# A change to a kernel

A Trainium2 kernel in raw Bass. Each change is traced through the code before it is run; then its result is given, and at the end why.

## The inputs

From the reference program:

~~~python
kernel_name = 'mk_seq_preln_d1_jaxref_r4_762ed8'
~~~

The reference program's inputs, by name, type and shape:

~~~text
L0_attn_x: float32 [8, 512, 256]
L0_attn_fWin: float32 [256, 1160]
L0_attn_fconvw: float32 [4, 1, 640]
L0_attn_fconvb: float32 [640]
L0_attn_fdtb: float32 [8]
L0_attn_fAlog: float32 [8]
L0_attn_fD: float32 [8]
L0_attn_fnormw: float32 [512]
L0_attn_fWout: float32 [512, 256]
L0_attn_bWin: float32 [256, 1160]
L0_attn_bconvw: float32 [4, 1, 640]
L0_attn_bconvb: float32 [640]
L0_attn_bdtb: float32 [8]
L0_attn_bAlog: float32 [8]
L0_attn_bD: float32 [8]
L0_attn_bnormw: float32 [512]
L0_attn_bWout: float32 [512, 256]
L0_attn_Wo: float32 [512, 256]
L0_attn_bo: float32 [256]
L0_ffn_W: float32 [256, 256]
L0_ffn_b: float32 [256]
L0_ffn_V_r: float32 [256, 32]
L0_ffn_C: float32 [256, 32]
~~~

## The kernel

This version passes the check below. Parts that the changes do not touch are left out, as marked.

~~~python
from contextlib import ExitStack
import concourse.bass as bass
from concourse import mybir
F32 = mybir.dt.float32
F32R = mybir.dt.float32r
BF16 = mybir.dt.bfloat16
ALU = mybir.AluOpType
ACT = mybir.ActivationFunctionType
P = 128
NB, T, D = 8, 512, 256
DI, NS, NH, HP = 512, 64, 8, 64
KW = 4
DPROJ = 2 * DI + 2 * NS + NH
Q = 128
NC = T // Q
KD = D // P
KI = DI // P
RANK = 32
EPS = 1e-5
A_FLOOR = -105.0
FAR = -32768.0
PIECES = 3
COLS = [2 * DI] + [DI + P * t for t in range(KI)] + [P * t for t in range(KI)]
NCONV = 1 + KI
NT = len(COLS)
ORDER = [list(range(NC)), list(reversed(range(NC)))]
BC = ["h0", "h1", "p0", "h2", "h3", "p1", "h4", "h5", "p2", "h6", "h7", "p3"]
WEIGHTS = [f"w{n}" for n in range(2 * KI + 1)]
TOK0, TOK1 = ([f"{d}{n}" for n in ("bt", "x0", "x1", "x2", "x3", "g", "s0", "s1")] for d in range(2))
FFN = ["t0", "t1", "f0", "f1", "t2", "t3", "f2", "f3"]
START = ["a0", "a1", "dtm", "dtt", "0S"] + WEIGHTS[0:KI] + ["0ST"] + WEIGHTS[KI:] + TOK0 + ["0s2", "1S", "1ST"]
LOOP = (TOK1 + ["0ss", "a0", "a1", "1s2", "0o0", "dtm", "0o1", "dtt", "0S", "0ST"]
        + TOK0 + ["1ss", "0s2", "1S", "1o0", "1o1", "1ST"] + FFN)
LAST = TOK1 + ["0ss", "1s2", "0o0", "0o1", "1ss", "1o0", "1o1"] + FFN
assert len(START) % 2 == 0 and len(LOOP) % 2 == 0
def misc_use(phase, it, name):
    if phase == "start":
# ... lines 38 to 44 left out
def build(nc, x, consts, selcol, win, convw, convb, dtb, alog, dskip, normw, woutT, wo, bo, ffT, ffb, vrT, cT, out):
    with ExitStack() as ctx:
        def sb(name, shape, dt=F32):
            return ctx.enter_context(nc.sbuf_tensor(name, shape, dt))
        def sem(name):
            return ctx.enter_context(nc.semaphore(name))
# ... lines 51 to 74 left out
        xin = sb("xin", [P, NC, D])
# ... lines 76 to 83 left out
        NCH = NC * NH
# ... lines 85 to 89 left out
        ss = sb("ss", [P, 2, NC])
# ... lines 91 to 112 left out
        sz = sb("sz", [P, 2, KI, T])
# ... lines 114 to 123 left out
        yg = sb("yg", [P, 2, KI, T])
# ... lines 125 to 127 left out
        NW = DPROJ - NH
# ... lines 129 to 136 left out
        def banks(name, n):
            return [ctx.enter_context(nc.psum_tensor(f"{name}{i}", [P, T], F32)) for i in range(n)]
        pj, sbk, py, mi = banks("pj", 2), banks("sbk", 2), banks("py", 2), banks("mi", 2)
# ... lines 140 to 143 left out
        py_full, py_free = ring("py")
# ... lines 145 to 169 left out
        def alone(eng):
            eng.sem_inc(passed, 1)
        block = ctx.enter_context(nc.Block())
        @block.sync
        def _(sp):
# ... lines 175 to 203 left out
            def copy_c(b, d):
                sp.wait_ge(bc_ready, 2 * b + d + 1)
                for dst in (cc[0:NS, d, :], cc[NS:P, d, :], cz[0:NS, :]):
                    sp.dma_start(dst, bcm[NS:P, d, :]).then_inc(cc_loaded[d], 16)
            def store(phase, it, b, c):
                bank, used = misc_use(phase, it, f"f{c}")
                sp.wait_ge(mi_free[bank], used + 2)
                alone(sp)
                sp.dma_start(out[b, Q * c:Q * c + Q, :], ot[:, c, :]).then_inc(out_stored, 16)
            copy_c(0, 0)
            copy_c(0, 1)
            with sp.Fori(0, NB - 1) as it:
                sp.wait_ge(xres_ready, it + 1)
                alone(sp)
                sp.dma_start(xin[:], x[it + 1].rearrange("(c p) d -> p c d", p=P)).then_inc(x_loaded, 16)
                copy_c(it + 1, 0)
                store("loop", it, it, 0)
                store("loop", it, it, 1)
                copy_c(it + 1, 1)
                store("loop", it, it, 2)
                store("loop", it, it, 3)
            for c in range(NC):
                store("last", 0, NB - 1, c)
            sp.wait_ge(out_stored, 16 * NC * NB + 1)
        @block.tensor
        def _(pe):
            def misc(phase, it, name):
                bank, used = misc_use(phase, it, name)
                pe.wait_ge(mi_free[bank], used + 1)
                return mi[bank], mi_full[bank]
            def fold_weights(uses):
                for n in uses:
                    ps, full = misc("start", 0, f"w{n}")
                    if n < 2 * KI:
                        d, t = divmod(n, KI)
                        for m in range(KD):
                            mm = pe.matmul(ps[:, 0:D], raw_woutT[:, 2 * d + m, P * t:P * t + P], raw_wo[:, 2 * d + m, :],
                                           start=(m == 0), stop=(m == KD - 1))
                    else:
                        for k in range(KD):
                            mm = pe.matmul(ps[:, D * k:D * k + D], raw_vrT[:, P * k:P * k + P], raw_cT, start=True, stop=True)
                    mm.then_inc(full, 1)
            def norm_transposed(phase, it, b):
                pe.wait_ge(xn_ready, NC * b + NC)
                for k in range(KD):
                    ps, full = misc(phase, it, f"a{k}")
                    for c in range(NC):
                        mm = pe.transpose(ps[:, Q * c:Q * c + Q], xn[:, c, P * k:P * k + P], ident)
                    mm.then_inc(full, 1)
            def released(phase, it, name):
                bank, used = misc_use(phase, it, name)
                pe.wait_ge(mi_free[bank], used + 2)
            def wait_xnt(phase, it):
                for k in range(KD):
                    released(phase, it, f"a{k}")
            def three_passes(ps, hi, lo):
                for k in range(KD):
                    pe.matmul(ps[:], hi(k), xnt_hi[:, k, :], start=(k == 0), stop=False)
                    pe.matmul(ps[:], hi(k), xnt_lo[:, k, :], start=False, stop=False)
                    mm = pe.matmul(ps[:], lo(k), xnt_hi[:, k, :], start=False, stop=(k == KD - 1))
                return mm
            def project(b, d, t):
                bank, used = pj_use(b, d, t)
                pe.wait_ge(pj_free[bank], used + 1)
                c0 = COLS[t]
                three_passes(pj[bank], lambda k: w_hi[:, d, k, c0:c0 + P],
                             lambda k: w_lo[:, d, k, c0:c0 + P]).then_inc(pj_full[bank], 1)
            def dt_project(phase, it):
                ps, full = misc(phase, it, "dtm")
                three_passes(ps, lambda k: wdt_hi[:, k, :], lambda k: wdt_lo[:, k, :]).then_inc(full, 1)
            def dt_transposed(phase, it):
                released(phase, it, "dtm")
                ps, full = misc(phase, it, "dtt")
                alone(pe)
                for c in range(NC):
                    mm = pe.transpose(ps[:, 2 * NH * c:2 * NH * (c + 1)], dt_t[:, Q * c:Q * c + Q], ident[0:2 * NH, 0:2 * NH])
                mm.then_inc(full, 1)
            def sums(phase, it, b, d):
                pe.wait_ge(al_ready, 2 * b + d + 1)
                ps, full = misc(phase, it, f"{d}S")
                av = al[:, d].rearrange("p c h -> p (c h)")
                pe.matmul(ps[:, 0:NCH], tri[d], av, start=True, stop=True)
                pe.matmul(ps[:, NCH:2 * NCH], ones, av, start=True, stop=True).then_inc(full, 1)
            def s_transposed(phase, it, b, d):
                pe.wait_ge(spc_ready, 2 * b + d + 1)
                ps, full = misc(phase, it, f"{d}ST")
                alone(pe)
                pb = ps[:, 0:T // 2].bitcast(BF16)
                for c in range(NC):
                    mm = pe.transpose(pb[:, Q * c:Q * c + Q], spc[:, c, :], identb[:])
                mm.then_inc(full, 1)
            def spread(b, d, name):
                bank, used = sb_use(b, d, name)
                pe.wait_ge(sb_free[bank], used + 1)
                n = int(name[1])
                w = sel[:, n, :] if name[0] == "h" else selp[:, 2 * n:2 * n + 2, :]
                mm = pe.matmul(sbk[bank][:], w, st_bf[:, d, :], start=True, stop=(name[0] == "p"))
                if name[0] == "h":
                    mm = pe.matmul(sbk[bank][:], identb[:], hide[:, d, :].unsqueeze(1).broadcast_to([P, NC, Q]),
                                   start=False, stop=True)
                mm.then_inc(sb_full[bank], 1)
# ... lines 305 to 309 left out
            def x_tokens(phase, it, d, j):
                ps, full = misc(phase, it, f"{d}x{j}")
                c = ORDER[d][j]
                for t in range(KI):
                    mm = pe.transpose(ps[:, P * t:P * t + P], xs[:, d, t, Q * c:Q * c + Q], ident)
                mm.then_inc(full, 1)
            def scores(phase, it, b, d):
                pe.wait_ge(cc_loaded[d], 48 * (b + 1))
                ps, full = misc(phase, it, f"{d}g")
                for c in range(NC):
                    mm = pe.matmul(ps[:, Q * c:Q * c + Q], bcm[:, d, Q * c:Q * c + Q], cz[:, Q * c:Q * c + Q],
                                   start=True, stop=True)
                mm.then_inc(full, 1)
            def state(phase, it, b, d, j):
                u = 2 * b + d
                if j == 0:
                    released(phase, it, f"{d}bt")
                pe.wait_ge(xw_ready, (NC - 1) * u + j + 1)
                ps, full = misc(phase, it, f"{d}s{j}")
                heads = xw[:, j, :].rearrange("p (r e q) -> p e r q", e=2, q=HP)
                for half in range(2):
                    mm = pe.matmul(ps[NS * half:NS * half + NS, 0:DI // 2].rearrange("p (r q) -> p r q", q=HP),
                                   btok[:, ORDER[d][j], :], heads[:, half], start=True, stop=True, skip_group_check=True)
                mm.then_inc(full, 1)
# ... lines 334 to 351 left out
            def squares(phase, it, b, d):
                pe.wait_ge(sqsum_ready, 2 * b + d + 1)
                ps, full = misc(phase, it, f"{d}ss")
                for c in range(NC):
                    mm = pe.matmul(ps[:, c:c + 1], sqsum[:, Q * c:Q * c + Q], ones[:, 0:1], start=True, stop=True)
                mm.then_inc(full, 1)
            def mix(phase, it, b, d, half):
                if half == 0:
                    pe.wait_ge(yg_ready, KI * (2 * b + d + 1))
                ps, full = misc(phase, it, f"{d}o{half}")
                for i in range(2):
                    c = 2 * half + i
                    for t in range(KI):
                        mm = pe.matmul(ps[:, D * i:D * i + D], yg[:, d, t, Q * c:Q * c + Q], wc[:, d, t, :],
                                       start=(t == 0), stop=(t == KI - 1))
                mm.then_inc(full, 1)
            def norm2_transposed(phase, it, b, c):
                pe.wait_ge(xn2_ready, NC * b + c + 1)
                ps, full = misc(phase, it, f"t{c}")
                for k in range(KD):
                    mm = pe.transpose(ps[:, P * k:P * k + P], xn2[:, c, P * k:P * k + P], ident)
                mm.then_inc(full, 1)
            def feed(phase, it, c):
                released(phase, it, f"t{c}")
                ps, full = misc(phase, it, f"f{c}")
                for k in range(KD):
                    mm = pe.matmul(ps[:, 0:D], xn2t[:, c % 2, k, :], wff[:, k, :], start=(k == 0), stop=(k == KD - 1))
                mm.then_inc(full, 1)
            def scan_start(phase, it, b, d):
                pe.wait_ge(bc_ready, 2 * b + d + 1)
                b_tokens(phase, it, d)
                pe.wait_ge(xs_ready, KI * (2 * b + d + 1))
                x_tokens(phase, it, d, 0)
                x_tokens(phase, it, d, 1)
                project(b, d, NT - 2)
                x_tokens(phase, it, d, 2)
                x_tokens(phase, it, d, 3)
                project(b, d, NT - 1)
                if d == 0:
                    released(phase, it, "0ST")
                spread(b, d, "h0")
                spread(b, d, "h1")
                scores(phase, it, b, d)
                spread(b, d, "p0")
            def reversed_scan(phase, it, b, nxt):
                more = phase == "loop"
                scan_start(phase, it, b, 1)
                spread(b, 1, "h2")
                state(phase, it, b, 1, 0)
                spread(b, 1, "h3")
                state(phase, it, b, 1, 1)
                squares(phase, it, b, 0)
                spread(b, 1, "p1")
                if more:
                    norm_transposed(phase, it, nxt)
                spread(b, 1, "h4")
                state(phase, it, b, 1, 2)
                mix(phase, it, b, 0, 0)
                if more:
                    wait_xnt(phase, it)
                    dt_project(phase, it)
                    project(nxt, 0, 0)
                outputs(phase, it, b, 1, 0)
                mix(phase, it, b, 0, 1)
                spread(b, 1, "h5")
                spread(b, 1, "p2")
                if more:
                    project(nxt, 0, 1)
                    dt_transposed(phase, it)
                outputs(phase, it, b, 1, 1)
                spread(b, 1, "h6")
                spread(b, 1, "h7")
                if more:
                    project(nxt, 0, 2)
                spread(b, 1, "p3")
                outputs(phase, it, b, 1, 2)
                if more:
                    project(nxt, 0, 3)
                    project(nxt, 0, 4)
                outputs(phase, it, b, 1, 3)
                if more:
                    project(nxt, 0, 5)
                    sums(phase, it, nxt, 0)
                    project(nxt, 0, 6)
                    s_transposed(phase, it, nxt, 0)
            def forward_scan(phase, it, b, last):
                more = phase == "loop"
                scan_start(phase, it, b, 0)
                project(b, 1, 0)
                spread(b, 0, "h2")
                state(phase, it, b, 0, 0)
                spread(b, 0, "h3")
                state(phase, it, b, 0, 1)
                if more:
                    squares(phase, it, last, 1)
                spread(b, 0, "p1")
                spread(b, 0, "h4")
                state(phase, it, b, 0, 2)
                sums(phase, it, b, 1)
                if more:
                    mix(phase, it, last, 1, 0)
                project(b, 1, 1)
                if more:
                    mix(phase, it, last, 1, 1)
                outputs(phase, it, b, 0, 0)
                spread(b, 0, "h5")
                spread(b, 0, "p2")
                s_transposed(phase, it, b, 1)
                outputs(phase, it, b, 0, 1)
                project(b, 1, 2)
                spread(b, 0, "h6")
                spread(b, 0, "h7")
                if more:
                    norm2_transposed(phase, it, last, 0)
                    norm2_transposed(phase, it, last, 1)
                spread(b, 0, "p3")
                project(b, 1, 3)
                outputs(phase, it, b, 0, 2)
                if more:
                    feed(phase, it, 0)
                    feed(phase, it, 1)
# ... lines 473 to 479 left out
                    feed(phase, it, 2)
                    feed(phase, it, 3)
                project(b, 1, 6)
                released(phase, it, "1ST")
            pe.wait_ge(c_loaded, 16 * 4)
            norm_transposed("start", 0, 0)
            wait_xnt("start", 0)
# ... lines 487 to 496 left out
            fold_weights(range(KI))
            s_transposed("start", 0, 0, 0)
            fold_weights(range(KI, 2 * KI + 1))
            pe.wait_ge(w_lo_ready[1], KD)
            forward_scan("start", 0, 0, None)
            with pe.Fori(0, NB - 1) as it:
                reversed_scan("loop", it, it, it + 1)
# ... lines 504 to 515 left out
        def _(act):
            def misc(phase, it, name):
                bank, used = misc_use(phase, it, name)
                act.wait_ge(mi_full[bank], used + 1)
                return mi[bank], mi_free[bank]
# ... lines 521 to 530 left out
            def fold_weights(uses):
                for n in uses:
                    d, t = divmod(n, KI)
                    ps, free = misc("start", 0, f"w{n}")
                    nc.scalar.activation(wc[:, d, t, :], ps[:, 0:D], ACT.Copy, scale=nw[:, d, t:t + 1]).then_inc(free, 1)
            def norm_high(phase, it):
                for k in range(KD):
                    ps, _ = misc(phase, it, f"a{k}")
                    nc.scalar.activation(xnt_hi[:, k, :], ps[:], ACT.Copy).then_inc(xnt_hi_ready, 1)
# ... lines 540 to 544 left out
            def soft_exp(b):
                act.wait_ge(na_ready, b + 1)
                nc.scalar.activation(e[:], na[:], ACT.Exp).then_inc(e_ready, 1)
# ... lines 548 to 550 left out
            def s_pieces(phase, it, d):
                ps, free = misc(phase, it, f"{d}ST")
                nc.scalar.activation(st_bf[:, d, :], ps[:, 0:T // 2].bitcast(BF16), ACT.Copy).then_inc(free, 1)
            def conv_start(b, d, t):
                bank, used = pj_use(b, d, t)
                u = 2 * b + d
                if t == 0 and not (isinstance(b, int) and b == d == 0):
                    act.wait_ge(xs_ready, KI * u)
                act.wait_ge(pj_full[bank], used + 1)
                nc.scalar.activation(xc[:, t, :], pj[bank][:], ACT.Identity, bias=cb[:, d, t:t + 1],
                                     scale=cw[:, d, t, KW - 1:KW]).then_inc(conv_first, 1)
# ... lines 562 to 568 left out
            def gate(b, d, t):
                bank, used = pj_use(b, d, t)
                act.wait_ge(pj_full[bank], used + 1)
                nc.scalar.activation(sz[:, d, t - NCONV, :], pj[bank][:], ACT.Silu).then_inc(pj_free[bank], 1)
# ... lines 573 to 595 left out
            def norm2(phase, it, c):
                ps, free = misc(phase, it, f"t{c}")
                nc.scalar.activation(xn2t[:, c % 2], ps[:, 0:D].rearrange("p (k n) -> p k n", k=KD), ACT.Copy).then_inc(free, 1)
            def spreads(b, d, *names):
                for name in names:
                    spread(b, d, name)
            def conv_ends(b, d, *tiles):
                for t in tiles:
                    conv_end(b, d, t)
            def gates(b, d, *tiles):
                for t in tiles:
                    gate(b, d, t)
            def scan_start(phase, it, b, d):
                b_tokens(phase, it, d)
                gates(b, d, NT - 2, NT - 1)
                decays(b, d)
                spreads(b, d, "h0", "h1", "p0")
            def reversed_scan(phase, it, b, nxt):
                more = phase == "loop"
                scan_start(phase, it, b, 1)
                spreads(b, 1, "h2", "h3", "p1")
                if more:
                    norm_high(phase, it)
                spreads(b, 1, "h4")
                if more:
                    dt_bias(phase, it)
                    conv_start(nxt, 0, 0)
                spreads(b, 1, "h5", "p2")
                if more:
                    conv_start(nxt, 0, 1)
                spreads(b, 1, "h6")
                if more:
                    soft_exp(nxt)
                spreads(b, 1, "h7")
                if more:
                    conv_start(nxt, 0, 2)
                spreads(b, 1, "p3")
                if more:
                    soft_log(nxt)
                    conv_start(nxt, 0, 3)
                    conv_ends(nxt, 0, 0, 1, 2)
                    conv_start(nxt, 0, 4)
                    conv_ends(nxt, 0, 3, 4)
                    gates(nxt, 0, 5, 6)
                    s_pieces(phase, it, 0)
            def forward_scan(phase, it, b):
                more = phase == "loop"
                scan_start(phase, it, b, 0)
                conv_start(b, 1, 0)
                spreads(b, 0, "h2", "h3", "p1", "h4")
                conv_start(b, 1, 1)
                spreads(b, 0, "h5", "p2")
                s_pieces(phase, it, 1)
                conv_start(b, 1, 2)
                spreads(b, 0, "h6", "h7")
                if more:
                    norm2(phase, it, 0)
                    norm2(phase, it, 1)
                spreads(b, 0, "p3")
                conv_start(b, 1, 3)
                conv_ends(b, 1, 0, 1, 2)
                conv_start(b, 1, 4)
                conv_ends(b, 1, 3, 4)
                if more:
                    norm2(phase, it, 2)
                    norm2(phase, it, 3)
                gates(b, 1, 5, 6)
            split_high(0)
            split_dt_high()
            norm_high("start", 0)
# ... lines 666 to 677 left out
            fold_weights(range(KI))
            s_pieces("start", 0, 0)
            fold_weights(range(KI, 2 * KI))
            forward_scan("start", 0, 0)
            with act.Fori(0, NB - 1) as it:
                reversed_scan("loop", it, it, it + 1)
                forward_scan("loop", it, it + 1)
# ... lines 685 to 688 left out
        def _(dve):
# ... lines 690 to 694 left out
            def misc(phase, it, name):
                bank, used = misc_use(phase, it, name)
                dve.wait_ge(mi_full[bank], used + 1)
                return mi[bank], mi_free[bank]
# ... lines 699 to 743 left out
            def norm_low(phase, it, b):
                for k in range(KD):
                    ps, free = misc(phase, it, f"a{k}")
                    dve.wait_ge(xnt_hi_ready, KD * b + k + 1)
                    dve.tensor_tensor(xnt_lo[:, k, :], ps[:], xnt_hi[:, k, :].bitcast(F32), ALU.subtract).then_inc(free, 1)
            def soft_in(phase, it, b):
                ps, free = misc(phase, it, "dtt")
                dve.tensor_copy(v[:].rearrange("p c n -> p (c n)"), ps[:, 0:2 * NCH]).then_inc(free, 1)
                bank, used = misc_use(phase, it, "dtt")
                dve.wait_ge(free, used + 2)
                dve.scalar_tensor_tensor(na[:], v[:], -1.0, v[:], ALU.mult, ALU.min).then_inc(na_ready, 1)
# ... lines 755 to 771 left out
            def dt_values(b, d):
                u = 2 * b + d
                cols = slice(NH * d, NH * d + NH)
                dve.wait_ge(r_ready, b + 1)
                dve.scalar_tensor_tensor(dt[:, d], v[:, :, cols], 0.0, r3[:, :, cols], ALU.max, ALU.add).then_inc(fin_step, 1)
                dve.wait_ge(fin_step, 2 * u + 1)
                dve.tensor_tensor(adt[:, d], dt[:, d], abc[:, :, cols], ALU.mult).then_inc(fin_step, 1)
                dve.wait_ge(fin_step, 2 * u + 2)
                dve.tensor_scalar(al[:, d], adt[:, d], A_FLOOR, None, ALU.max).then_inc(al_ready, 1)
            def s_values(phase, it, b, d):
                ps, free = misc(phase, it, f"{d}S")
                _, used = misc_use(phase, it, f"{d}S")
                dve.tensor_copy(s_all[:, d].rearrange("p s c h -> p (s c h)"), ps[:, 0:2 * NCH]).then_inc(free, 1)
                dve.wait_ge(free, used + 2)
                s, end = (s_all[:, d, i].rearrange("p c h -> p (c h)") for i in range(2))
                dve.tensor_scalar(neg_s[:, d], s, -1.0, None, ALU.mult).then_inc(s_ready, 1)
                dve.tensor_tensor(wd[:, d], end, s, ALU.subtract).then_inc(wd_ready, 1)
# ... lines 789 to 800 left out
            def x_tokens(phase, it, d, j):
                ps, free = misc(phase, it, f"{d}x{j}")
                c = ORDER[d][j]
                dve.tensor_tensor(xdt[:, c, :].rearrange("p (h q) -> p h q", h=NH), ps[:].rearrange("p (h q) -> p h q", h=NH),
                                  dt[:, d, c, :].unsqueeze(2).broadcast_to([P, NH, HP]), ALU.mult).then_inc(free, 1)
            def scores(phase, it, b, d):
                ps, free = misc(phase, it, f"{d}g")
                dve.tensor_copy(gm[:], ps[:]).then_inc(free, 1)
            def weights(phase, it, b, d, h):
                u = 2 * b + d
                if h == 0:
                    bank, used = misc_use(phase, it, f"{d}g")
                    dve.wait_ge(mi_free[bank], used + 2)
                bank, used = sb_use(b, d, f"h{h}")
                dve.wait_ge(sb_free[bank], used + 2)
                dve.tensor_tensor(mx[:, h % 4, :], lx[:, h % 2, :], gm[:], ALU.mult).then_inc(m_ready, 1)
# ... lines 817 to 829 left out
            def outputs(b, d, p):
                u = 2 * b + d
                bank, used = py_use(b, d, p)
                dve.wait_ge(py_full[bank], used + 1)
                dve.scalar_tensor_tensor(yg[:, d, p, :], xs[:, d, p, :], dsk[:, d, p:p + 1], py[bank][:], ALU.mult,
                                         ALU.add).then_inc(py_free[bank], 1)
                dve.wait_ge(py_free[bank], used + 2)
                dve.tensor_tensor(yg[:, d, p, :], yg[:, d, p, :], sz[:, d, p, :], ALU.mult).then_inc(yg_ready, 1)
            def squares(phase, it, d):
                ps, free = misc(phase, it, f"{d}ss")
                dve.tensor_copy(ss[:, d, :], ps[:, 0:NC]).then_inc(free, 1)
            def mix(phase, it, b, d, half):
                ps, free = misc(phase, it, f"{d}o{half}")
                if half == 0:
                    dve.wait_ge(xres_ready, b + 1)
                    dve.wait_ge(rms_ready, 2 * b + d + 1)
                for i in range(2):
                    c = 2 * half + i
                    mm = dve.scalar_tensor_tensor(xres[:, c, :], ps[:, D * i:D * i + D], rms[:, d, c:c + 1], xres[:, c, :],
                                                  ALU.mult, ALU.add)
                mm.then_inc(free, 1)
            def norm2_stats(phase, it, b):
                for half in range(2):
                    bank, used = misc_use(phase, it, f"1o{half}")
                    dve.wait_ge(mi_free[bank], used + 2)
                norm_stats(xres, st2, mv2, ln2_stats, ln2_mv, b)
            def norm2_scale(b):
                dve.wait_ge(ln2_rstd, b + 1)
                norm_scale(xn2, xres, mv2, rstd2, xn2_ready)
            def feed(phase, it, b, c):
                ps, free = misc(phase, it, f"f{c}")
                if c == 0:
                    dve.wait_ge(otb_ready, b + 1)
                dve.tensor_tensor(ot[:, c, :], ps[:, 0:D], ot[:, c, :], ALU.add).then_inc(free, 1)
            def scan_start(phase, it, b, d):
                for j in range(NC):
                    x_tokens(phase, it, d, j)
                scores(phase, it, b, d)
                weights(phase, it, b, d, 0)
                weights(phase, it, b, d, 1)
            def reversed_scan(phase, it, b, nxt):
                more = phase == "loop"
                if more:
                    norm1_stats(nxt)
                scan_start(phase, it, b, 1)
                if more:
                    norm1_scale(nxt)
                state(phase, it, b, 1, 0)
                weights(phase, it, b, 1, 2)
                state(phase, it, b, 1, 1)
                squares(phase, it, 0)
                if more:
                    norm_low(phase, it, nxt)
                weights(phase, it, b, 1, 3)
                state(phase, it, b, 1, 2)
                mix(phase, it, b, 0, 0)
                if more:
                    conv(nxt, 0, 0)
                outputs(b, 1, 0)
                mix(phase, it, b, 0, 1)
                weights(phase, it, b, 1, 4)
                weights(phase, it, b, 1, 5)
                if more:
                    soft_in(phase, it, nxt)
                    conv(nxt, 0, 1)
                outputs(b, 1, 1)
                weights(phase, it, b, 1, 6)
                weights(phase, it, b, 1, 7)
                if more:
                    soft_mid(nxt)
                    conv(nxt, 0, 2)
                outputs(b, 1, 2)
                if more:
                    conv(nxt, 0, 3)
                    soft_out(nxt)
                    dt_values(nxt, 0)
                    conv(nxt, 0, 4)
                outputs(b, 1, 3)
                if more:
                    s_values(phase, it, nxt, 0)
            def forward_scan(phase, it, b, last):
                more = phase == "loop"
                dt_values(b, 1)
                scan_start(phase, it, b, 0)
                state(phase, it, b, 0, 0)
                weights(phase, it, b, 0, 2)
                state(phase, it, b, 0, 1)
                if more:
                    squares(phase, it, 1)
                conv(b, 1, 0)
                weights(phase, it, b, 0, 3)
                state(phase, it, b, 0, 2)
                s_values(phase, it, b, 1)
                if more:
                    mix(phase, it, last, 1, 0)
                conv(b, 1, 1)
                if more:
                    mix(phase, it, last, 1, 1)
                outputs(b, 0, 0)
                if more:
                    norm2_stats(phase, it, last)
                weights(phase, it, b, 0, 4)
                weights(phase, it, b, 0, 5)
                outputs(b, 0, 1)
                conv(b, 1, 2)
                if more:
                    norm2_scale(last)
                weights(phase, it, b, 0, 6)
                weights(phase, it, b, 0, 7)
                conv(b, 1, 3)
                outputs(b, 0, 2)
                if more:
                    feed(phase, it, last, 0)
                    feed(phase, it, last, 1)
                conv(b, 1, 4)
                outputs(b, 0, 3)
                if more:
                    feed(phase, it, last, 2)
                    feed(phase, it, last, 3)
# ... lines 949 to 982 left out
        def _(pool):
# ... lines 984 to 995 left out
            def norm2(b):
                pool.wait_ge(ln2_mv, NC * (b + 1))
                inv_sqrt(mv2[:, :, 1], ve2[:], rstd2[:], 1.0, ln2_ve, ln2_rstd, b)
# ... lines 999 to 1028 left out
            def decayed_c(b, d, p):
                bank, used = sb_use(b, d, f"p{p}")
                pool.wait_ge(sb_free[bank], used + 2)
                if p >= 2:
                    bank, used = py_use(b, d, p - 2)
                    pool.wait_ge(py_full[bank], used + 1)
                pool.tensor_tensor(c2[:, p % 2, :], cc[:, d, :], es[:, p % 2, :], ALU.mult).then_inc(c2_ready, 1)
            def decayed_state(phase, it, b, d, j):
                bank, used = misc_use(phase, it, f"{d}s{j - 1}")
                pool.wait_ge(mi_free[bank], used + 2)
                o = ORDER[d][j] * NH
                pool.tensor_tensor(hs[:].rearrange("p r (e q) -> p (r e) q", e=2),
                                   hst[:, j - 1].rearrange("p r (e q) -> p (r e) q", e=2),
                                   e_end[:, d, o:o + NH].unsqueeze(2).broadcast_to([P, NH, HP]), ALU.mult).then_inc(hs_ready, 1)
            def squares(b, d, tiles):
                u = 2 * b + d
                n = 2 * KI - 2
                for t in tiles:
                    pool.wait_ge(yg_ready, KI * u + t + 1)
                    if t >= 2:
                        pool.wait_ge(sq_step, n * u + 2 * t - 1)
# ... lines 1050 to 1060 left out
            def scan_start(phase, it, b, d):
                for j in range(NC - 1):
                    decayed_x(phase, it, b, d, j)
                decayed_state(phase, it, b, d, 1)
                decayed_c(b, d, 0)
                decayed_state(phase, it, b, d, 2)
            def reversed_scan(phase, it, b, nxt):
                more = phase == "loop"
                if more:
                    norm1(nxt)
                scan_start(phase, it, b, 1)
                root_mean_square(phase, it, b, 0)
                decayed_c(b, 1, 1)
                decayed_c(b, 1, 2)
                decayed_c(b, 1, 3)
                squares(b, 1, range(KI - 1))
                if more:
                    pieces(nxt, 0)
                squares(b, 1, [KI - 1])
            def forward_scan(phase, it, b, last):
                more = phase == "loop"
                scan_start(phase, it, b, 0)
                if more:
                    root_mean_square(phase, it, last, 1)
                decayed_c(b, 0, 1)
                pieces(b, 1)
                if more:
                    norm2(last)
                decayed_c(b, 0, 2)
                if more:
                    result_bias(phase, it, last)
                decayed_c(b, 0, 3)
                if more:
                    pool.wait_ge(xn2_ready, NC * (last + 1))
                    pool.wait_ge(otb_ready, last + 1)
                    keep_x(b)
                squares(b, 0, range(KI))
            pool.wait_ge(setup_done, 1)
            norm1(0)
            pool.wait_ge(setup_done, 2)
# ... lines 1101 to 1112 left out
_DIRS = ("f", "b")
_OUT = ((NB, T, D), "float32")
# ... lines 1115 to 1142 left out
def kernel(**inputs):
# ... lines 1144 to 1148 left out
    ap = {k[3:]: nc.dram_tensor(k, v.shape, mybir.dt.from_np(v.dtype), kind="ExternalInput").ap() for k, v in arrays.items()}
    out = nc.dram_tensor("out", _OUT[0], mybir.dt.from_np(np.dtype(_OUT[1])), kind="ExternalOutput").ap()
# ... lines 1151 to 1157 left out
~~~

## The check

Each version is built for the chip and then run in the instruction-level simulator with its race detector on. The run must end, and the outputs must be finite and agree with the reference within bounds. A version can fail by a data race, a semaphore race, a deadlock, NaN or inf, wrong values, a read of memory that it has not written, or a refusal by the build. The simulator fills memory that was never written with NaN and refuses most reads of bytes that still belong to an earlier tile. The race detector takes semaphore waits and drains, with what follows from them, as order. Queue order serves between TensorE's matmuls and transposes, except in the row-tile case below; on another engine it does not order a compute instruction's write after an earlier compute instruction's read, whatever the distance. It also counts as data races, when nothing orders them, two engines on one PSUM bank and 32-partition quadrant, reads included; two matmuls from different row tiles of one tiling mode into one bank and quadrant; and two Pool instructions in which different Q7 cores both read or both write the same 16 partitions, the cores being counted from each operand's start partition. A wait on an engine's compute instruction covers its earlier compute instructions. Most reads of SBUF or PSUM bytes last written under another tensor's name are refused, padding included.

## Change 1, to the kernel above

~~~diff
--- before.py
+++ after.py
@@ -26,12 +26,12 @@
 ORDER = [list(range(NC)), list(reversed(range(NC)))]
 BC = ["h0", "h1", "p0", "h2", "h3", "p1", "h4", "h5", "p2", "h6", "h7", "p3"]
 WEIGHTS = [f"w{n}" for n in range(2 * KI + 1)]
-TOK0, TOK1 = ([f"{d}{n}" for n in ("bt", "x0", "x1", "x2", "x3", "g", "s0", "s1")] for d in range(2))
 FFN = ["t0", "t1", "f0", "f1", "t2", "t3", "f2", "f3"]
-START = ["a0", "a1", "dtm", "dtt", "0S"] + WEIGHTS[0:KI] + ["0ST"] + WEIGHTS[KI:] + TOK0 + ["0s2", "1S", "1ST"]
-LOOP = (TOK1 + ["0ss", "a0", "a1", "1s2", "0o0", "dtm", "0o1", "dtt", "0S", "0ST"]
-        + TOK0 + ["1ss", "0s2", "1S", "1o0", "1o1", "1ST"] + FFN)
-LAST = TOK1 + ["0ss", "1s2", "0o0", "0o1", "1ss", "1o0", "1o1"] + FFN
+START = (["a0", "a1", "dtm", "dtt", "0S"] + WEIGHTS[0:KI] + ["0ST"] + WEIGHTS[KI:]
+         + ["0bt", "0x0", "0x1", "0x2", "0x3", "0g", "0s0", "0s1", "0s2", "1S", "1ST"])
+LOOP = (["1bt", "1x0", "1x1", "1x2", "1x3", "a0", "a1", "1g", "1s0", "1s1", "dtm", "0ss", "1s2", "0o0", "dtt", "0o1", "0S", "0ST"]
+        + ["0bt", "0x0", "0x1", "0x2", "0x3", "0g", "0s0", "0s1", "1ss", "0s2", "1S", "1o0", "1o1", "1ST"] + FFN)
+LAST = ["1bt", "1x0", "1x1", "1x2", "1x3", "1g", "1s0", "1s1", "0ss", "1s2", "0o0", "0o1", "1ss", "1o0", "1o1"] + FFN
 assert len(START) % 2 == 0 and len(LOOP) % 2 == 0
 def misc_use(phase, it, name):
     if phase == "start":
@@ -210,18 +210,25 @@
                 sp.wait_ge(mi_free[bank], used + 2)
                 alone(sp)
                 sp.dma_start(out[b, Q * c:Q * c + Q, :], ot[:, c, :]).then_inc(out_stored, 16)
+            def load_x(b):
+                sp.wait_ge(xres_ready, b)
+                alone(sp)
+                sp.dma_start(xin[:], x[b].rearrange("(c p) d -> p c d", p=P)).then_inc(x_loaded, 16)
             copy_c(0, 0)
             copy_c(0, 1)
-            with sp.Fori(0, NB - 1) as it:
-                sp.wait_ge(xres_ready, it + 1)
-                alone(sp)
-                sp.dma_start(xin[:], x[it + 1].rearrange("(c p) d -> p c d", p=P)).then_inc(x_loaded, 16)
+            def turn(it, more):
                 copy_c(it + 1, 0)
                 store("loop", it, it, 0)
                 store("loop", it, it, 1)
                 copy_c(it + 1, 1)
+                if more:
+                    load_x(it + 2)
                 store("loop", it, it, 2)
                 store("loop", it, it, 3)
+            load_x(1)
+            with sp.Fori(0, NB - 2) as it:
+                turn(it, True)
+            turn(NB - 2, False)
             for c in range(NC):
                 store("last", 0, NB - 1, c)
             sp.wait_ge(out_stored, 16 * NC * NB + 1)
@@ -383,61 +390,64 @@
                 pe.wait_ge(xs_ready, KI * (2 * b + d + 1))
                 x_tokens(phase, it, d, 0)
                 x_tokens(phase, it, d, 1)
-                project(b, d, NT - 2)
+                project(b, d, NT - 1)
                 x_tokens(phase, it, d, 2)
                 x_tokens(phase, it, d, 3)
-                project(b, d, NT - 1)
                 if d == 0:
                     released(phase, it, "0ST")
                 spread(b, d, "h0")
                 spread(b, d, "h1")
-                scores(phase, it, b, d)
-                spread(b, d, "p0")
             def reversed_scan(phase, it, b, nxt):
                 more = phase == "loop"
                 scan_start(phase, it, b, 1)
+                if more:
+                    norm_transposed(phase, it, nxt)
+                scores(phase, it, b, 1)
+                spread(b, 1, "p0")
                 spread(b, 1, "h2")
                 state(phase, it, b, 1, 0)
                 spread(b, 1, "h3")
                 state(phase, it, b, 1, 1)
+                if more:
+                    wait_xnt(phase, it)
+                    dt_project(phase, it)
+                    project(nxt, 0, 0)
                 squares(phase, it, b, 0)
                 spread(b, 1, "p1")
-                if more:
-                    norm_transposed(phase, it, nxt)
                 spread(b, 1, "h4")
                 state(phase, it, b, 1, 2)
                 mix(phase, it, b, 0, 0)
                 if more:
-                    wait_xnt(phase, it)
-                    dt_project(phase, it)
-                    project(nxt, 0, 0)
+                    project(nxt, 0, 1)
                 outputs(phase, it, b, 1, 0)
+                if more:
+                    dt_transposed(phase, it)
                 mix(phase, it, b, 0, 1)
                 spread(b, 1, "h5")
                 spread(b, 1, "p2")
-                if more:
-                    project(nxt, 0, 1)
-                    dt_transposed(phase, it)
                 outputs(phase, it, b, 1, 1)
+                if more:
+                    project(nxt, 0, 2)
                 spread(b, 1, "h6")
                 spread(b, 1, "h7")
-                if more:
-                    project(nxt, 0, 2)
                 spread(b, 1, "p3")
                 outputs(phase, it, b, 1, 2)
                 if more:
                     project(nxt, 0, 3)
+                    sums(phase, it, nxt, 0)
                     project(nxt, 0, 4)
                 outputs(phase, it, b, 1, 3)
                 if more:
                     project(nxt, 0, 5)
-                    sums(phase, it, nxt, 0)
+                    s_transposed(phase, it, nxt, 0)
                     project(nxt, 0, 6)
-                    s_transposed(phase, it, nxt, 0)
+                    project(nxt, 0, 7)
             def forward_scan(phase, it, b, last):
                 more = phase == "loop"
                 scan_start(phase, it, b, 0)
                 project(b, 1, 0)
+                scores(phase, it, b, 0)
+                spread(b, 0, "p0")
                 spread(b, 0, "h2")
                 state(phase, it, b, 0, 0)
                 spread(b, 0, "h3")
@@ -447,13 +457,13 @@
                 spread(b, 0, "p1")
                 spread(b, 0, "h4")
                 state(phase, it, b, 0, 2)
+                project(b, 1, 1)
                 sums(phase, it, b, 1)
                 if more:
                     mix(phase, it, last, 1, 0)
-                project(b, 1, 1)
+                outputs(phase, it, b, 0, 0)
                 if more:
                     mix(phase, it, last, 1, 1)
-                outputs(phase, it, b, 0, 0)
                 spread(b, 0, "h5")
                 spread(b, 0, "p2")
                 s_transposed(phase, it, b, 1)
@@ -461,12 +471,12 @@
                 project(b, 1, 2)
                 spread(b, 0, "h6")
                 spread(b, 0, "h7")
+                spread(b, 0, "p3")
+                outputs(phase, it, b, 0, 2)
                 if more:
                     norm2_transposed(phase, it, last, 0)
                     norm2_transposed(phase, it, last, 1)
-                spread(b, 0, "p3")
                 project(b, 1, 3)
-                outputs(phase, it, b, 0, 2)
                 if more:
                     feed(phase, it, 0)
                     feed(phase, it, 1)
@@ -480,6 +490,7 @@
                     feed(phase, it, 2)
                     feed(phase, it, 3)
                 project(b, 1, 6)
+                project(b, 1, 7)
                 released(phase, it, "1ST")
             pe.wait_ge(c_loaded, 16 * 4)
             norm_transposed("start", 0, 0)
@@ -497,6 +508,7 @@
             fold_weights(range(KI))
             s_transposed("start", 0, 0, 0)
             fold_weights(range(KI, 2 * KI + 1))
+            project(0, 0, NT - 2)
             pe.wait_ge(w_lo_ready[1], KD)
             forward_scan("start", 0, 0, None)
             with pe.Fori(0, NB - 1) as it:
@@ -607,59 +619,56 @@
                     gate(b, d, t)
             def scan_start(phase, it, b, d):
                 b_tokens(phase, it, d)
-                gates(b, d, NT - 2, NT - 1)
+                gates(b, d, NT - 1)
                 decays(b, d)
-                spreads(b, d, "h0", "h1", "p0")
+                spreads(b, d, "h0", "h1")
             def reversed_scan(phase, it, b, nxt):
                 more = phase == "loop"
                 scan_start(phase, it, b, 1)
-                spreads(b, 1, "h2", "h3", "p1")
                 if more:
                     norm_high(phase, it)
-                spreads(b, 1, "h4")
+                spreads(b, 1, "p0", "h2", "h3")
                 if more:
                     dt_bias(phase, it)
                     conv_start(nxt, 0, 0)
+                spreads(b, 1, "p1", "h4")
+                if more:
+                    conv_start(nxt, 0, 1)
+                    soft_exp(nxt)
                 spreads(b, 1, "h5", "p2")
                 if more:
-                    conv_start(nxt, 0, 1)
-                spreads(b, 1, "h6")
-                if more:
-                    soft_exp(nxt)
-                spreads(b, 1, "h7")
-                if more:
                     conv_start(nxt, 0, 2)
-                spreads(b, 1, "p3")
+                spreads(b, 1, "h6", "h7", "p3")
                 if more:
                     soft_log(nxt)
                     conv_start(nxt, 0, 3)
                     conv_ends(nxt, 0, 0, 1, 2)
                     conv_start(nxt, 0, 4)
                     conv_ends(nxt, 0, 3, 4)
-                    gates(nxt, 0, 5, 6)
+                    gates(nxt, 0, 5)
                     s_pieces(phase, it, 0)
+                    gates(nxt, 0, 6, 7)
             def forward_scan(phase, it, b):
                 more = phase == "loop"
                 scan_start(phase, it, b, 0)
                 conv_start(b, 1, 0)
-                spreads(b, 0, "h2", "h3", "p1", "h4")
+                spreads(b, 0, "p0", "h2", "h3", "p1", "h4")
                 conv_start(b, 1, 1)
                 spreads(b, 0, "h5", "p2")
                 s_pieces(phase, it, 1)
                 conv_start(b, 1, 2)
-                spreads(b, 0, "h6", "h7")
+                spreads(b, 0, "h6", "h7", "p3")
                 if more:
                     norm2(phase, it, 0)
                     norm2(phase, it, 1)
-                spreads(b, 0, "p3")
                 conv_start(b, 1, 3)
                 conv_ends(b, 1, 0, 1, 2)
                 conv_start(b, 1, 4)
-                conv_ends(b, 1, 3, 4)
                 if more:
                     norm2(phase, it, 2)
                     norm2(phase, it, 3)
-                gates(b, 1, 5, 6)
+                conv_ends(b, 1, 3, 4)
+                gates(b, 1, 5, 6, 7)
             split_high(0)
             split_dt_high()
             norm_high("start", 0)
@@ -678,6 +687,7 @@
             fold_weights(range(KI))
             s_pieces("start", 0, 0)
             fold_weights(range(KI, 2 * KI))
+            gates(0, 0, 7)
             forward_scan("start", 0, 0)
             with act.Fori(0, NB - 1) as it:
                 reversed_scan("loop", it, it, it + 1)
@@ -833,8 +843,6 @@
                 dve.wait_ge(py_full[bank], used + 1)
                 dve.scalar_tensor_tensor(yg[:, d, p, :], xs[:, d, p, :], dsk[:, d, p:p + 1], py[bank][:], ALU.mult,
                                          ALU.add).then_inc(py_free[bank], 1)
-                dve.wait_ge(py_free[bank], used + 2)
-                dve.tensor_tensor(yg[:, d, p, :], yg[:, d, p, :], sz[:, d, p, :], ALU.mult).then_inc(yg_ready, 1)
             def squares(phase, it, d):
                 ps, free = misc(phase, it, f"{d}ss")
                 dve.tensor_copy(ss[:, d, :], ps[:, 0:NC]).then_inc(free, 1)
@@ -861,88 +869,94 @@
                 if c == 0:
                     dve.wait_ge(otb_ready, b + 1)
                 dve.tensor_tensor(ot[:, c, :], ps[:, 0:D], ot[:, c, :], ALU.add).then_inc(free, 1)
-            def scan_start(phase, it, b, d):
-                for j in range(NC):
+            def tokens(phase, it, d, *chunks):
+                for j in chunks:
                     x_tokens(phase, it, d, j)
-                scores(phase, it, b, d)
-                weights(phase, it, b, d, 0)
-                weights(phase, it, b, d, 1)
             def reversed_scan(phase, it, b, nxt):
                 more = phase == "loop"
+                def w(*heads):
+                    for h in heads:
+                        weights(phase, it, b, 1, h)
                 if more:
                     norm1_stats(nxt)
-                scan_start(phase, it, b, 1)
+                tokens(phase, it, 1, 0, 1)
                 if more:
                     norm1_scale(nxt)
+                tokens(phase, it, 1, 2, 3)
+                scores(phase, it, b, 1)
+                w(0, 1)
+                if more:
+                    norm_low(phase, it, nxt)
                 state(phase, it, b, 1, 0)
-                weights(phase, it, b, 1, 2)
+                w(2)
                 state(phase, it, b, 1, 1)
                 squares(phase, it, 0)
-                if more:
-                    norm_low(phase, it, nxt)
-                weights(phase, it, b, 1, 3)
+                w(3)
                 state(phase, it, b, 1, 2)
+                if more:
+                    conv(nxt, 0, 0)
                 mix(phase, it, b, 0, 0)
-                if more:
-                    conv(nxt, 0, 0)
                 outputs(b, 1, 0)
+                if more:
+                    soft_in(phase, it, nxt)
                 mix(phase, it, b, 0, 1)
-                weights(phase, it, b, 1, 4)
-                weights(phase, it, b, 1, 5)
-                if more:
-                    soft_in(phase, it, nxt)
+                w(4)
+                if more:
                     conv(nxt, 0, 1)
+                w(5)
                 outputs(b, 1, 1)
-                weights(phase, it, b, 1, 6)
-                weights(phase, it, b, 1, 7)
                 if more:
                     soft_mid(nxt)
+                w(6, 7)
+                if more:
                     conv(nxt, 0, 2)
                 outputs(b, 1, 2)
                 if more:
-                    conv(nxt, 0, 3)
                     soft_out(nxt)
                     dt_values(nxt, 0)
+                    conv(nxt, 0, 3)
+                    s_values(phase, it, nxt, 0)
+                outputs(b, 1, 3)
+                if more:
                     conv(nxt, 0, 4)
-                outputs(b, 1, 3)
-                if more:
-                    s_values(phase, it, nxt, 0)
             def forward_scan(phase, it, b, last):
                 more = phase == "loop"
+                def w(*heads):
+                    for h in heads:
+                        weights(phase, it, b, 0, h)
+                tokens(phase, it, 0, *range(NC))
                 dt_values(b, 1)
-                scan_start(phase, it, b, 0)
+                scores(phase, it, b, 0)
+                w(0, 1)
                 state(phase, it, b, 0, 0)
-                weights(phase, it, b, 0, 2)
+                w(2)
                 state(phase, it, b, 0, 1)
                 if more:
                     squares(phase, it, 1)
+                w(3)
+                state(phase, it, b, 0, 2)
                 conv(b, 1, 0)
-                weights(phase, it, b, 0, 3)
-                state(phase, it, b, 0, 2)
                 s_values(phase, it, b, 1)
                 if more:
                     mix(phase, it, last, 1, 0)
+                outputs(b, 0, 0)
+                if more:
+                    mix(phase, it, last, 1, 1)
+                    norm2_stats(phase, it, last)
+                w(4, 5)
                 conv(b, 1, 1)
-                if more:
-                    mix(phase, it, last, 1, 1)
-                outputs(b, 0, 0)
-                if more:
-                    norm2_stats(phase, it, last)
-                weights(phase, it, b, 0, 4)
-                weights(phase, it, b, 0, 5)
                 outputs(b, 0, 1)
+                if more:
+                    norm2_scale(last)
+                w(6, 7)
                 conv(b, 1, 2)
-                if more:
-                    norm2_scale(last)
-                weights(phase, it, b, 0, 6)
-                weights(phase, it, b, 0, 7)
+                outputs(b, 0, 2)
                 conv(b, 1, 3)
-                outputs(b, 0, 2)
                 if more:
                     feed(phase, it, last, 0)
                     feed(phase, it, last, 1)
+                outputs(b, 0, 3)
                 conv(b, 1, 4)
-                outputs(b, 0, 3)
                 if more:
                     feed(phase, it, last, 2)
                     feed(phase, it, last, 3)
@@ -1040,6 +1054,10 @@
                 pool.tensor_tensor(hs[:].rearrange("p r (e q) -> p (r e) q", e=2),
                                    hst[:, j - 1].rearrange("p r (e q) -> p (r e) q", e=2),
                                    e_end[:, d, o:o + NH].unsqueeze(2).broadcast_to([P, NH, HP]), ALU.mult).then_inc(hs_ready, 1)
+            def gate(b, d, p):
+                bank, used = py_use(b, d, p)
+                pool.wait_ge(py_free[bank], used + 2)
+                pool.tensor_tensor(yg[:, d, p, :], yg[:, d, p, :], sz[:, d, p, :], ALU.mult).then_inc(yg_ready, 1)
             def squares(b, d, tiles):
                 u = 2 * b + d
                 n = 2 * KI - 2
@@ -1071,12 +1089,18 @@
                 scan_start(phase, it, b, 1)
                 root_mean_square(phase, it, b, 0)
                 decayed_c(b, 1, 1)
+                gate(b, 1, 0)
                 decayed_c(b, 1, 2)
+                squares(b, 1, [0])
+                gate(b, 1, 1)
                 decayed_c(b, 1, 3)
-                squares(b, 1, range(KI - 1))
+                squares(b, 1, [1])
+                gate(b, 1, 2)
+                squares(b, 1, [2])
                 if more:
                     pieces(nxt, 0)
-                squares(b, 1, [KI - 1])
+                gate(b, 1, 3)
+                squares(b, 1, [3])
             def forward_scan(phase, it, b, last):
                 more = phase == "loop"
                 scan_start(phase, it, b, 0)
@@ -1086,15 +1110,21 @@
                 pieces(b, 1)
                 if more:
                     norm2(last)
+                gate(b, 0, 0)
                 decayed_c(b, 0, 2)
                 if more:
                     result_bias(phase, it, last)
+                gate(b, 0, 1)
                 decayed_c(b, 0, 3)
                 if more:
                     pool.wait_ge(xn2_ready, NC * (last + 1))
                     pool.wait_ge(otb_ready, last + 1)
                     keep_x(b)
-                squares(b, 0, range(KI))
+                squares(b, 0, [0, 1])
+                gate(b, 0, 2)
+                squares(b, 0, [2])
+                gate(b, 0, 3)
+                squares(b, 0, [3])
             pool.wait_ge(setup_done, 1)
             norm1(0)
             pool.wait_ge(setup_done, 2)
~~~

### Trace

**Step 1, the diff in order.**
- Lists: `a0 a1` move ahead of `1g`, `dtm` ahead of `0ss`, and `dtt` ahead of `0o1`. These decide the `mi` bank and count.
- Sync: `load_x`; `xin`, `x_loaded`, `xres_ready`. The loop is peeled to NB-2 trips plus one turn.
- Tensor: `norm_transposed` goes ahead of `scores`, `project(…,7)` goes to the end of the preceding scan, and `p0`, `sums`, `mix`, `outputs` and the `norm2` transposes shift. Rings `pj`, `mi`, `sbk`, `py`.
- Tensor start: `project(0,0,NT - 2)` is added.
- Scalar: the same reorder for `gates`, `spreads`, `norm_high`, `dt_bias`, `soft_exp`; `sz[:, d, 2]` is written earlier.
- Vector `outputs`: the `sz` product and the `yg_ready` increment leave.
- Vector scans: reordered, `norm_low` after `scores` and `w(0, 1)`.
- Pool: new `gate` on `yg`, `sz`, `py_free`, `yg_ready`; `squares` is split into several calls.

**Step 2, lengths and order of the lists.** START has 5+4+1+5+11 = 26 names. LOOP has 18+14+8 = 40, as before, so both stay even. In the loop the tensor queue takes `1bt 1x0 1x1 1x2 1x3 a0 a1 1g 1s0 1s1 dtm 0ss 1s2 0o0 dtt 0o1 0S 0ST`, which equals the list. The forward half, `0bt … 0g 0s0 0s1 1ss 0s2 1S 1o0 1o1 1ST`, agrees too. The producer side is consistent.

**Step 3, project 7.** Does the `pj` order change? Per (b,d) the tiles still go 0..8: 0..7 in the preceding scan and 8 in `scan_start`. The scalar queue takes 5, 6, 7, then 8 in its `scan_start`. For the first scan, `project(0, 0, NT - 2)` pairs with `gates(0, 0, 7)`. `pj_use` is left out, but the order of uses is unchanged.

**Step 4, the moved product on Pool.** Is `sz` written before Pool reads it? The scalar queue runs `gates(b, d, NT - 1)` before spread `p0`, and Pool's `decayed_c(b, d, 0)` waits `sb_free[bank], used + 2`, reached only after that bank's consumer frees `p0` (the body of the scalar `spread` is left out). Pool then waits `py_free[bank], used + 2` before touching `yg`, which covers the vector write. For the overwrite of `sz[:, 0]` in the next batch, tensor `mix(b, 0, 0)` waits `yg_ready, KI * (2 * b + d + 1)` ahead of `project(nxt, 0, 5)`, and the scalar gate waits that project's `pj_full`. For d = 1, `mix(last, 1, 0)` precedes `project(b, 1, 5)` likewise. Both operands are in SBUF at partition 0, so Pool may take them and its cores keep to their own partitions. `squares` still waits `yg_ready, KI * u + t + 1`, now satisfied by Pool's own preceding gate. Those lines close the hazard.

**Step 5, the first forward scan.** Can Pool stall there? `gate(0,0,0)` follows `pieces(0,1)`. It needs vector `outputs(0,0,0)`, which follows `s_values(0,1)` and hence tensor `sums(0,1)`. `sums` waits `al_ready`, given by `dt_values(0,1)`, now after the tokens but before `scores`. Tensor `outputs(…,0)` follows `sums`, so no wait points backwards. `dt_values` needs only `r_ready` from the start phase. The start phase appears to get through, as far as printed lines show.

**Step 6, the `mi` ring in the first loop trip.** The names have indices 0 `1bt`, 1 `1x0`, 2 `1x1`, 3 `1x2`, 4 `1x3`, 5 `a0`, 6 `a1`, 7 `1g`. The body of `misc_use` is left out; alternating over the two banks puts `a0` and `1g` in bank 1 and `a1` in bank 0. Let bank 1 have U uses before this trip. Then `1x0` has used = U, `1x2` U+1, `a0` U+2 and `1g` U+3.

Tensor `scores` calls `misc`, which runs `pe.wait_ge(mi_free[bank], used + 1)`: it needs `mi_free[1]` ≥ U+4. The base is 1, and each release adds one, so U+4 needs the release of `a0`.

Who releases `a0`? Scalar `norm_high` takes `ps, _ = misc(...)` and increments only `xnt_hi_ready`. Vector `norm_low` does `ALU.subtract).then_inc(free, 1)`. So the vector queue alone releases it.

Where is that on the vector queue? The new order is `tokens(…, 2, 3)`, `scores(phase, it, b, 1)`, `w(0, 1)`, then `norm_low(phase, it, nxt)`. Vector `scores` starts with `dve.wait_ge(mi_full[bank], used + 1)`, that is `mi_full[1]` ≥ U+4. The fills so far are U, then `1x0`, `1x2`, `a0`: U+3. The fourth is `1g`.

**Step 7, does anything break the circle?** Tensor `scores` waits for vector `norm_low(a0)`; vector `norm_low` stands behind vector `scores`; vector `scores` waits for tensor `scores`. The page on PSUM in the Trainium skill calls the Vector queue strict FIFO, so the blocked wait holds the later `norm_low`. It also has matmuls start in program order, and the tensor wait likewise stands before the `1g` matmuls.

Could another bank mapping save it? With two banks, if `a0` and `a1` differ, `1g` shares with one of them, and both are released only in `norm_low`. If they shared one bank, tensor `norm_transposed` would already block on `a1`. No two-bank ring in list order escapes.

Could an earlier step prevent reaching this point? The tensor side needs `xn_ready` from `norm1_scale(nxt)`, which is ahead of `tokens(…, 2, 3)` on the vector queue and depends on `load_x(1)` and Pool `norm1`. With it or without it, the trip cannot pass.

In the unchanged kernel, `scores` came before `norm_transposed` on the tensor queue, and vector `norm_low` came after `state(…, 1)` and `squares`, so the same wait met `1x2`'s release, not `a0`'s.

**Step 8, remaining places.** Later vector and tensor orders in that scan (`0ss`, `1s2`, `0o0`, `dtt`, `0o1`) agree. Sync's `load_x(it + 2)` waits `xres_ready, it + 2` and covers batches 2..7 over six trips; batch 1 precedes the loop. Any trouble there would come after trip 0.

**Step 9, weighing.** No race was found in the start phase. The circle between tensor `scores`, vector `scores` and vector `norm_low` arises in loop trip 0 on every schedule, so the forecast is a hang there.

Verdict before the run: it deadlocks (chance of passing: 3 in 100).

### Result

The version deadlocked.

~~~text
DeadlockException: Deadlock detected!
simulate(): machine quiescent with 23 timeline(s) still parked — deadlock:
  Core 0: PE waits for ACT, ACT waits for PE.
  The program has branches, so an instruction said to be still to come may never run.
  Core 0: PE is stuck at I-622 (Matmult, kernel.py:327): mi_free1 (Sem115) is 16 and must be >= 17. ACT I-1845 (Activation, kernel.py:565) would add 1, but comes 69 instructions after I-3378, where ACT is stuck; 30 more instructions would add to it.
  Core 0: ACT is stuck at I-3378 (FusedRegOps, just before kernel.py:603): sb_full0 (Sem104) is 7 and must be >= 8. PE I-595 (Matmult, kernel.py:309) adds 1 on each pass of its loop, and PE is stuck in that loop at I-622; 17 more instructions would add to it.
  Core 0: DVE is stuck at I-2369 (TensorCopy, kernel.py:818): mi_full1 (Sem113) is 16 
~~~

## Trying a fix

Steps 6 and 7 found it: `mi_free1` at 16, needing 17, is tensor `scores` awaiting `a0`; `mi_full1` at 16 is vector `scores` awaiting `1g` (message cut there); `sb_full0` 7 of 8 is scalar awaiting `p0`. `norm_low` must release `a0` before vector `scores`, keeping the new lists.

~~~diff
--- before.py
+++ after.py
@@ -884,8 +884,8 @@
                     norm1_scale(nxt)
                 tokens(phase, it, 1, 2, 3)
+                if more:
+                    norm_low(phase, it, nxt)
                 scores(phase, it, b, 1)
                 w(0, 1)
-                if more:
-                    norm_low(phase, it, nxt)
                 state(phase, it, b, 1, 0)
                 w(2)
~~~

`norm_low` now follows the releases of `1x2` and `1x3`, which `a0` and `a1` need, and `norm_high` has already run ahead of scalar `p0`. Its release lets `1g` be filled. `project(b, 1, NT - 1)` precedes both transposes, so `xnt_lo` is no longer read. The remaining printed waits point forward; a race involving Pool `gate`, or an order resting on left-out helper bodies, is the main risk. Chance of passing: 82 in 100.

The patched version passed the check.

The run confirms that releasing `a0` and `a1` before vector `scores` cures the fault; the patched version was not run on a chip. Given up is the place of `norm_low` after `w(0, 1)`: these now wait behind it. With `1g` ahead of `a0` in LOOP and tensor `scores` ahead of `norm_transposed`, `1g` would not wait for that trip's `norm_low` either; that takes back part of the reorder. Reading `sb_full0` as `p0` rests on the left-out scalar `spread` and `sb_use`.

## Why change 1 failed

The deciding rule is strict FIFO on the Vector queue, from the PSUM page of the Trainium skill: a release queued behind an unmet wait cannot arrive. The waits come from the code. Before the change, `1g` stood ahead of `a0` in the list and on the tensor queue, so its bank was free without `norm_low`. A chip would hang too.

The trace in hindsight. Steps 6 and 7 decided it and hold: the circle is tensor `scores`, vector `scores`, vector `norm_low`, which the message's PE–ACT wording does not name. One side claim is false: step 8's "Any trouble there would come after trip 0". `turn(0, True)` calls `load_x(2)` within trip 0. That call stands behind the store of `f0`, which needs vector `feed` in the forward scan of the same trip, so it lies beyond the circle and the forecast stands. Steps 3, 4 and 6 rested partly on the left-out `pj_use`, `spread` and `misc_use`. The stall in trip 0 shows that the start phase got through, which settles step 5's doubt. The patched version passed, so the check found no second fault behind the first.

To carry over. When uses of a shared PSUM ring are reordered, find for each use the queue that releases the previous use of its bank. Then check that this release does not stand, on that in-order queue, behind a wait that needs the use being filled, directly or through other queues.
